# A change to a kernel

A Trainium2 kernel in raw Bass. Each change is traced through the code before it is run; then its result is given, and at the end why.

## The kernel

This version passes the check below. Parts that the changes do not touch are left out, as marked.

~~~python
from contextlib import ExitStack
import numpy as np
import concourse.bass as bass
from concourse import mybir
from concourse.alu_op_type import AluOpType as ALU
ACT = mybir.ActivationFunctionType
AX = mybir.AxisListType
F32 = mybir.dt.float32
F32R = mybir.dt.float32r
BF16 = mybir.dt.bfloat16
SIDE = 16
T = SIDE * SIDE
C = 192
CC = 96
NC = C // CC
HD = 16
NH = C // HD
HPC = CC // HD
P = 128
NG = 3
GH = 4
NPR = 6
DMA_WARM = (9, 30, 22, 20)
AHEAD = 6
NREG = 16
# ... lines 26 to 31 left out
GN_GROUP = C // 32
GN_EPS = 1e-5
LN_EPS = 1e-5
NREL = 2 * SIDE - 1
QK_SCALE = HD ** -0.5
# ... lines 37 to 52 stand in the diff
        XN = sb("XN", [CC, NC, T])
        FL = sb("FL", [CC, NC, T])
        DV = sb("DV", [CC, NC, T])
        SQ = sb("SQ", [CC, NC, T])
        EPS = sb("EPS", [P, 1])
        VE = sb("VE", [CC, T])
        Y0 = sb("Y0", [CC, T])
        YN = sb("YN", [CC, T])
        QF = sb("QF", [CC, NC, T])
        KF = sb("KF", [CC, NC, T])
        QH = sb("QH", [CC, NC, T], F32R)
# ... lines 64 to 75 stand in the diff
        VR = sb("VR", [P, NH, 32])
        PR = sb("PR", [P, NPR, 2 * T])
        PG = [sb(f"PG{i}", [P, T]) for i in range(2)]
        NM = [sb(f"NM{i}", [P, 2, P], F32R) for i in range(2)]
        MT = [sb(f"MT{i}", [P, T], F32R) for i in range(2)]
        U = [sb(f"U{i}", [P, T]) for i in range(2)]
        LD = [sb(f"LD{i}", [P, T]) for i in range(2)]
        RD = [sb(f"RD{i}", [P, T]) for i in range(2)]
        O = [sb(f"O{i}", [P, T]) for i in range(NG)]
        STAT = sb("STAT", [CC, NC, 6])
# ... lines 86 to 92 stand in the diff
        W1 = sb("W1", [CC, NC, FF])
# ... lines 94 to 101 stand in the diff
        HOT = sb("HOT", [P, T])
        MASK = sb("MASK", [P, T])
        BSEL = sb("BSEL", [P, P])
        PCOL = sb("PCOL", [P, 3])
        ABT = sb("ABT", [P, 2, NH])
        ABH = sb("ABH", [P, 2, NH], F32R)
        ABL = sb("ABL", [P, 2, NH])
        ABS = sb("ABS", [P, 3, NH])
        REGT = sb("REGT", [CC, NC, P])
        KRF = sb("KRF", [CC, NC, NREG])
        KRH = sb("KRH", [CC, NC, NREG], F32R)
        KRL = sb("KRL", [CC, NC, NREG], F32R)
# ... lines 114 to 116 left out
        IDR = sb("IDR", [P, P], F32R)
        SELM = sb("SELM", [P, GH, P], F32R)
        SELR = sb("SELR", [P, GH, 32])
        RINGS = [[ps(f"RING{r}{i}", [P, 512]) for i in range(2)] for r in range(2)]
        PA = ps("PA", [P, 512])
        PB = ps("PB", [P, 512])
# ... lines 123 to 132 stand in the diff
                found.append(("e", l, h))
            if l == 1:
                found += [("f", l, m) for m in range(FM // 2)]
# ... lines 136 to 155 stand in the diff
                 ("b1", B1, "b1"), ("wo2", WO[2], "wo2"), ("w3", WQKV[3], "w3"), ("wo3", WO[3], "wo3")]
        names = [f"{name} loaded" for name, _, _ in loads]
        names += ["ident", "backgrounds", "warm", "keys zero", "act chain", "dve chain", "pool chain", "hot rows",
                  "zero rows", "kr psum", "kr f", "kr parts", "kr stack", "vr psum", "vr", "ab cols",
# ... lines 160 to 174 stand in the diff
        signals |= {name: {1: 0} for name in ("kr f", "vr", "hid")}
        names += [name for name in signals if name not in names]
        sems = {name: ctx.enter_context(nc.semaphore(name.replace(" ", "_"))) for name in names}
        def sem(name):
            return sems[name]
        def upto(name, l, count):
            return sems[name], sum(c for k, c in signals[name].items() if k < l) + count
        def loaded(eng, *what):
            for name in what:
                eng.wait_ge(sem(f"{name} loaded"), 16)
        def vec(name, i):
            return VECS[:, VEC[name] + i:VEC[name] + i + 1]
        block = ctx.enter_context(nc.Block())
        @block.sync
        def _(sync):
            def load(wanted):
                for name, tile, src in wanted:
                    dst = tile[:, :, :] if len(tile.shape) == 3 else tile[:, :]
# ... lines 193 to 198 left out
        def _(pool):
# ... lines 200 to 207 left out
            for col in (slice(0, KEY0), slice(REG1, KW)):
                g.memset(KS[:, :, col].bitcast(F32), 0.0).then_inc(sem("keys zero"), 1)
            pool.wait_ge(sem("keys zero"), 2)
            loaded(pool, "vecs")
# ... lines 212 to 227 stand in the diff
                .then_inc(sem("hot rows"), 16)
            for stack in (KS[48:64, :, KEY0:REG1], QS[0][48:64, :, :], QS[1][48:64, :, :]):
                pool.dma_start(stack, a["zeros"]).then_inc(sem("zero rows"), 16)
            def move(l, signal, src, row, done):
                pool.wait_ge(*upto(signal, l, signals[signal][l]))
                stack = KS[row:row + HD, :, KEY0:REG1] if done == "k stack" else QS[l % 2][row:row + HD, :, :]
                pool.dma_start(stack, src[:, :, :]).then_inc(sem(done), 16)
            for l in range(LAYERS):
                if l == 2:
# ... lines 237 to 268 stand in the diff
        def _(act):
            n = [0]
            def link(ins):
                n[0] += 1
                ins.then_inc(sem("act chain"), 1)
                act.wait_ge(sem("act chain"), n[0])
            A = nc.scalar.activation
# ... lines 276 to 281 stand in the diff
                act.wait_ge(*upto("ve", l, 1))
                link(A(GT[:, 1, :], GT[:, 0, :], ACT.Ln))
                A(GT[:, 2, :], GT[:, 1, :], ACT.Exp, scale=-0.5).then_inc(sem("y0"), 1)
            def layer_norm(t):
                for i in range(NC):
                    act.wait_ge(*upto("dev", t, i + 1))
                    A(SQ[:, i, :], DV[:, i, :], ACT.Square).then_inc(sem("sq"), 1)
                act.wait_ge(*upto("ln var psum", t, 1))
                A(Y0[:, :], PB[0:CC, 0:T], ACT.Ln, bias=EPS[0:CC, :]).then_inc(sem("ln ln"), 1)
                act.wait_ge(*upto("ln ln", t, 1))
                A(Y0[:, :], Y0[:, :], ACT.Exp, scale=-0.5).then_inc(sem("ln y0"), 1)
                g, b = ("ln1g", "ln1b") if t == 1 else ("ln3g", "ln3b")
                for i in range(NC):
                    act.wait_ge(*upto("ln t", t, i + 1))
# ... lines 296 to 325 stand in the diff
                    act.wait_ge(*upto("scores", l, GH * (g - 1)))
                A(MT[g % 2][:, :], PA[:, 0:T], ACT.Copy).then_inc(sem("mt"), 1)
            def probs(l, h):
                act.wait_ge(*upto("scores", l, h + 1))
                if h >= NPR:
                    act.wait_ge(*upto("pv", l, h - NPR + 1))
                A(PR[:, h % NPR, :], slot("e", l, h)[:, :], ACT.Exp).then_inc(sem("probs"), 1)
            def reg_probs(l, g):
                act.wait_ge(*upto("reg psum", l, g + 1))
                if g >= 2:
                    act.wait_ge(*upto("pv", l, GH * (g - 1)))
                A(PG[g % 2][:, :], slot("r", l, g)[:, 0:T], ACT.Exp).then_inc(sem("reg probs"), 1)
            def recip(l, g):
# ... lines 339 to 341 left out
                link(A(LD[g % 2][:, :], PC[g % 2][:, T:2 * T], ACT.Ln))
                A(RD[g % 2][:, :], LD[g % 2][:, :], ACT.Exp, scale=-1.0).then_inc(sem("rd"), 1)
            act.preload_act_table_set("natural_log_exp_and_others")
            for l in range(LAYERS):
                rsqrt_gn(l)
# ... lines 347 to 353 stand in the diff
                    act.wait_ge(sem("kr psum"), 1)
                    for i in range(NC):
                        A(KRF[:, i, :], slot("kr", 0, 0)[0:CC, i * NREG:(i + 1) * NREG], ACT.Identity,
                          bias=vec("bk2", i)).then_inc(sem("kr f"), 1)
# ... lines 358 to 376 left out
                            .then_inc(sem("hid"), 1)
                    act.preload_act_table_set("natural_log_exp_and_others")
        @block.vector
        def _(dve):
            n = [0]
            def link(ins):
                n[0] += 1
                ins.then_inc(sem("dve chain"), 1)
                dve.wait_ge(sem("dve chain"), n[0])
            V = nc.vector
            def selectors():
                dve.wait_ge(sem("ident"), 1)
                V.tensor_copy(IDR[:, :], IDF[:, :]).then_inc(sem("idr"), 1)
                V.tensor_copy(SELM[:, :, :], IDF[:, 0:GH, None].to_broadcast([P, GH, P])).then_inc(sem("sels"), 1)
            def reg_selector():
                dve.wait_ge(sem("backgrounds"), 1)
# ... lines 393 to 405 stand in the diff
                link(V.scalar_tensor_tensor(out=ABS[r, 0:2], in0=ABL[r], scalar=PCOL[r, 1:2], in1=ABS[r, 0:2],
                                            op0=ALU.mult, op1=ALU.add))
                V.tensor_tensor(ABS[r, 2], ABS[r, 0], ABS[r, 1], ALU.subtract).then_inc(sem("ab cols"), 1)
            def group_norm(l, dst):
                for i in range(NC):
                    V.bn_stats(STAT[:, i, :], X[:, i, :]).then_inc(sem("channel stats"), 1)
                for i in range(NC):
                    dve.wait_ge(*upto("channel stats", l, i + 1))
                    V.bn_aggr(MS[:, i, :], STAT[:, i, :]).then_inc(sem("channel means"), 1)
                for i in range(NC):
                    dve.wait_ge(*upto("channel means", l, i + 1))
                    V.scalar_tensor_tensor(out=MS[:, i, 1:2], in0=MS[:, i, 0:1], scalar=MS[:, i, 0:1],
                                           in1=MS[:, i, 1:2], op0=ALU.mult, op1=ALU.add)\
                        .then_inc(sem("stats"), 1)
# ... lines 420 to 423 left out
                                       op0=ALU.add, op1=ALU.subtract).then_inc(sem("ve"), 1)
# ... lines 425 to 432 left out
                                    ALU.subtract, ALU.mult).then_inc(sem("xn"), 1)
# ... lines 434 to 449 left out
            def hi_lo(src, hi, lo, src_ready, hi_signal, hi_ready, lo_signal):
                dve.wait_ge(*src_ready)
                V.tensor_copy(hi, src).then_inc(sem(hi_signal), 1)
                dve.wait_ge(*hi_ready)
                V.tensor_tensor(lo, src, hi.bitcast(F32), ALU.subtract).then_inc(sem(lo_signal), 1)
            def rotate(l, dst, plain, swapped, b, bp, ready, done):
# ... lines 456 to 465 left out
                V.tensor_tensor(dst[:, :, :], RF[0][:, :, :], RF[1][:, :, :], ALU.add).then_inc(sem(done), 1)
            def queries_keys(l):
                if l == 1:
                    loaded(dve, "rope")
                    rotate(l, QF, PA, PC[0], "bq1", "bqp", "q psum", "qf")
                    hi_lo(QF[:, :, :], QH[:, :, :], QL[:, :, :], upto("qf", 1, 1), "qh", upto("qh", 1, 1), "ql")
# ... lines 472 to 484 stand in the diff
                                               scalar=vec(f"bk{l}", i), in1=KH[:, i, :].bitcast(F32), op0=ALU.add,
                                               op1=ALU.subtract).then_inc(sem("kl"), 1)
                dve.wait_ge(*upto("v psum", l, 1))
                if l == 0:
                    dve.wait_ge(sem("backgrounds"), 2)
                    loaded(dve, "vb")
                for c in range(2):
                    V.tensor_tensor(VX[:, c, :, 0:HD],
                                    slot("v", l, 0)[:, c * C:(c + 1) * C].rearrange("p (h d) -> p h d", h=NH),
# ... lines 494 to 505 stand in the diff
                    dve.wait_ge(*upto("mt psum", l, g - 1))
                dve.wait_ge(*upto("max psum", l, h + 1))
                n_keys = WINDOW if l == 2 else T
                V.tensor_reduce(NM[g % 2][:, :, h % GH],
                                slot("m", l, h)[:, 0:2 * n_keys].rearrange("p (q k) -> p q k", q=2),
                                AX.X, ALU.max, negate=True).then_inc(sem("max"), 1)
            def unnormalised(l, g):
                dve.wait_ge(*upto("pv", l, GH * (g + 1)))
                if g >= 2:
                    dve.wait_ge(*upto("o", l, g - 1))
                V.tensor_copy(U[g % 2][:, :], PC[g % 2][:, 0:T]).then_inc(sem("u"), 1)
            def normalised(l, g):
# ... lines 518 to 522 left out
                V.tensor_tensor(O[g][:, :], LD[g % 2][:, :], U[g % 2][:, :], ALU.mult).then_inc(sem("o"), 1)
            def registers():
                hi_lo(KRF[:, :, :], KRH[:, :, :], KRL[:, :, :], (sem("kr f"), NC), "kr parts", (sem("kr parts"), 1),
                      "kr parts")
# ... lines 527 to 533 stand in the diff
                    V.tensor_scalar(VR[q, j:NH:GH, 0:HD],
                                    VRB[q, :].rearrange("p (h d) -> p h d", h=NH)[:, j:NH:GH], PCOL[q, 2:3], None,
                                    ALU.mult).then_inc(sem("vr"), 1)
                    V.tensor_copy(VR[q, j:NH:GH, HD:32], PCOL[q, 2:3, None].to_broadcast([32, NG, HD]))\
                        .then_inc(sem("vr"), 1)
            selectors()
            loaded(dve, "x")
            for l in range(LAYERS):
# ... lines 542 to 558 left out
                if l != 1:
                    for i in range(NC):
                        ins = V.scalar_tensor_tensor(out=X[:, i, :], in0=PB[0:CC, i * T:(i + 1) * T],
# ... lines 562 to 581 left out
        def _(pe):
            M = nc.tensor.matmul
# ... lines 584 to 586 left out
            def take(*use):
                if number[use] >= 2:
                    former = uses[RING_OF[use[0]]][number[use] - 2]
                    for name, count in readers(*former):
                        pe.wait_ge(*upto(name, former[1], count))
                return slot(*use)
            def project(psum, w, c0, src, ready, n_ready):
                for m in range(NC):
                    for k in range(NC):
                        pe.wait_ge(ready, n_ready)
                        ins = M(psum[0:CC, m * T:(m + 1) * T], w[:, k, c0 + m * CC:c0 + (m + 1) * CC], src[:, k, :],
                                start=(k == 0), stop=(k == NC - 1))
                return ins
            def relative(l):
                pe.wait_ge(sem("rel b1"), 1)
                pe.wait_ge(sem("rel b2"), 1)
                pe.wait_ge(*upto("q b1", l, 1))
# ... lines 604 to 617 stand in the diff
                for q in range(2):
                    if l == 2:
                        keys = slice(0, WINDOW) if q == 0 else slice(REG1 + NREG - WINDOW, REG1 + NREG)
                    else:
                        keys = slice(KEY0, REG1)
                    n_keys = keys.stop - keys.start
                    ins = M(s[:, q * n_keys:(q + 1) * n_keys], QS[l % 2][:, h, q * P:(q + 1) * P], KS[:, h, keys],
                            start=True, stop=True)
                ins.then_inc(sem("max psum"), 1)
            def turn_maxima(l, g):
                pe.wait_ge(*upto("max", l, GH * (g + 1)))
# ... lines 629 to 633 left out
                for q in range(2):
                    ins = M(PA[:, q * P:(q + 1) * P], NM[g % 2][:, q, :], IDR[:, :], start=True, stop=True)
                ins.then_inc(sem("mt psum"), 1)
            def reg_scores(l, g):
# ... lines 638 to 640 left out
                for j in range(GH):
                    dst = s[32 * j:32 * j + 32, 0:T]
                    M(dst, KS[:, GH * g + j, REG1:KW].bitcast(F32), QS[l % 2][:, GH * g + j, :].bitcast(F32),
                      start=True, stop=False)
                    ins = M(dst, SELR[:, j, :], MT[g % 2][:, :].bitcast(F32), start=False, stop=True)
                ins.then_inc(sem("reg psum"), 1)
            def scores(l, h):
                s = take("e", l, h)
                pe.wait_ge(*upto("mt", l, h // GH + 1))
                for k in range(2):
                    dst = s[:, k * T:(k + 1) * T]
                    M(dst, KS[:, h, KEY0 + k * P:KEY0 + (k + 1) * P], QS[l % 2][:, h, :], start=True, stop=False)
                    ins = M(dst, SELM[:, h % GH, :], MT[h // GH % 2][:, :], start=False, stop=True)
                ins.then_inc(sem("scores"), 1)
            def values(l, h):
# ... lines 656 to 660 left out
                        pe.wait_ge(sem("vr"), 1 + 2 * GH)
# ... lines 662 to 665 left out
                dst = PC[g % 2][32 * j:32 * j + 32, 0:T]
                for k in range(2):
                    ins = M(dst, VX[:, k, h, :], PR[:, h % NPR, k * T:(k + 1) * T], start=(k == 0),
                            stop=(k == 1 and l != 2))
                if l == 2:
                    ins = M(dst, VR[:, h, :], PG[g % 2][:, :], start=False, stop=True)
# ... lines 672 to 678 left out
            def out_project(l, g):
# ... lines 680 to 682 left out
                for m in range(NC):
                    ins = M(PB[0:CC, m * T:(m + 1) * T], WO[l][:, g, m * CC:(m + 1) * CC], O[g][:, :],
# ... lines 685 to 687 left out
            def registers():
                s = take("kr", 0, 0)
                loaded(pe, "w2", "regt")
                pe.wait_ge(sem("k scaled"), 2 + SCALED.index("w2"))
                for m in range(NC):
                    for k in range(NC):
                        ins = M(s[0:CC, m * NREG:(m + 1) * NREG], WQKV[2][:, k, C + m * CC:C + (m + 1) * CC],
# ... lines 695 to 697 left out
                for k in range(NC):
                    ins = M(s[:, 0:C], REGT[:, k, :], WQKV[2][:, k, 2 * C:3 * C], start=(k == 0),
                            stop=(k == NC - 1))
                ins.then_inc(sem("vr psum"), 1)
            def layer_norm(t, free, ready, n_ready):
                pe.wait_ge(ready, n_ready)
                for k in range(NC):
                    ins = M(PA[0:CC, 0:T], ONESC[:, :], FL[:, k, :], start=(k == 0), stop=(k == NC - 1))
                ins.then_inc(sem("ln mean"), 1)
                keep_warm(free, 4)
                for k in range(NC):
                    pe.wait_ge(*upto("sq", t, k + 1))
                    ins = M(PB[0:CC, 0:T], ONESC[:, :], SQ[:, k, :], start=(k == 0), stop=(k == NC - 1))
# ... lines 711 to 716 left out
            for l in range(LAYERS):
                free = take("v", l, 0)[:, :]
                keep_warm(free, 9 if l == 0 else 12)
                if l == 0:
                    loaded(pe, "gavg")
                pe.wait_ge(*upto("stats", l, NC))
                M(PA[0:CC, 0:2 * NC], GAVG[:, :], MS[:, :, :], start=True, stop=True)\
                    .then_inc(sem("gstats"), 1)
# ... lines 725 to 741 stand in the diff
                s = take("v", l, 0)
# ... lines 743 to 749 stand in the diff
                if l == 0:
                    registers()
                    pe.wait_ge(sem("hot rows"), 16)
                    pe.wait_ge(sem("zero rows"), 48)
                    pe.wait_ge(sem("backgrounds"), 4)
                if l == 1:
                    pe.wait_ge(sem("ab rows"), NH)
                if l == 2:
# ... lines 758 to 767 stand in the diff
                turn_maxima(l, 0)
                for_maxima(l, AHEAD - 1)
                for h in range(NH):
                    g, j = h // GH, h % GH
# ... lines 772 to 791 left out
                if l == 1:
# ... lines 793 to 797 left out
                    for m in range(FM // 2):
                        s = take("f", 1, m)
                        for i in range(2):
                            for k in range(NC):
                                c = 2 * m + i
                                ins = M(s[:, i * T:(i + 1) * T], W1[:, k, c * P:(c + 1) * P], XN[:, k, :], start=(k == 0),
                                        stop=(k == NC - 1))
                        ins.then_inc(sem("hid psum"), 1)
                    for c in range(FM):
                        pe.wait_ge(sem("hid"), c + 1)
                        for m in range(NC):
                            ins = M(PA[0:CC, m * T:(m + 1) * T], W2[:, c, m * CC:(m + 1) * CC], hidden(c),
                                    start=(c == 0 and m == 0), stop=(c == FM - 1), skip_group_check=True)
                    ins.then_inc(sem("ff psum"), 1)
def layouts(inp):
# ... lines 813 to 820 stand in the diff
        return v.reshape(NC, CC).T
    def by_quadrant(w):
        padded = np.zeros((NG, GH, 32, C), f32)
        padded[:, :, :HD] = w.reshape(NG, GH, HD, C)
        return np.ascontiguousarray(padded.transpose(1, 2, 0, 3).reshape(P, NG, C))
# ... lines 826 to 846 stand in the diff
              "b2": L["L1_conv_b2"]}
    for name, v in named.items():
        vecs[:, VEC[name]:VEC[name] + NC] = column(v)
# ... lines 850 to 861 stand in the diff
    angle = (place.astype(f32)[:, None] / timescale).astype(f32)
    sin, cos = np.sin(angle).T, np.cos(angle).T
    rope = np.stack([np.repeat(np.concatenate([cos, cos]), HPC, 0), np.repeat(np.concatenate([-sin, sin]), HPC, 0)], 1)
# ... lines 865 to 883 stand in the diff
    for l in range(LAYERS):
        arrays[f"w{l}"] = chunks(wqkv[l])
        arrays[f"wo{l}"] = by_quadrant(wo[l])
    return {name: np.ascontiguousarray(v, dtype=f32) for name, v in arrays.items()}
# ... lines 888 to 898 left out
~~~

## The check

Each version is built for the chip and then run in the instruction-level simulator with its race detector on. The run must end, and the outputs must be finite and agree with the reference within bounds. A version can fail by a data race, a semaphore race, a deadlock, NaN or inf, wrong values, a read of memory that it has not written, or a refusal by the build. The simulator fills memory that was never written with NaN and refuses most reads of bytes that still belong to an earlier tile.

## Change 1, to the kernel above

~~~diff
--- before.py
+++ after.py
@@ -37,16 +37,18 @@
 MASKED = -2.0 ** 100
 LAYERS = 4
 REL_LAYERS = (0, 3)
-TERMS = ((0, 0), (0, 1), (1, 0), (0, 2), (1, 1), (2, 0))
+TERMS = ((0, 0), (0, 1), (1, 2))
+Q2 = NG * P
 VEC = {name: 2 * n for n, name in enumerate(
     [f"bk{l}" for l in range(LAYERS)] + ["bkp"]
     + [f"{v}{l}" for l in range(LAYERS) for v in ("bq", "bo")] + ["bqp", "ln1g", "ln1b", "ln3g", "ln3b", "b2"])}
 SCALED = ("w0", "w2", "w1", "wp", "w3")
-REL_ROWS = {"row h": 64, "row l": 80, "col h": 96, "col l": 112}
 def build(nc, a, out):
     with ExitStack() as ctx:
         def sb(name, shape, dt=F32):
             return ctx.enter_context(nc.sbuf_tensor(name, shape, dt))
+        def key_column(l):
+            return Q2 if l in REL_LAYERS else C
         def ps(name, shape):
             return ctx.enter_context(nc.psum_tensor(name, shape, F32))
         X = sb("X", [CC, NC, T])
@@ -64,12 +66,15 @@
         QL = sb("QL", [CC, NC, T], F32R)
         KH = sb("KH", [CC, NC, T], F32R)
         KL = sb("KL", [CC, NC, T], F32R)
-        QB = sb("QB", [CC, 3, NC, T], BF16)
-        QC = sb("QC", [CC, 3 * NC, SIDE, SIDE], BF16)
-        QR = sb("QR", [CC, NC, T])
+        QD = sb("QD", [P, NG, T])
+        QHL = sb("QHL", [P, NG, T], F32R)
+        QB = sb("QB", [P, 2, NG, T], BF16)
+        QC = sb("QC", [P, 2 * NG, SIDE, SIDE], BF16)
+        QR = sb("QR", [P, NG, T])
+        Q1 = sb("Q1", [64, NG, T], BF16)
         RF = [sb(f"RF{i}", [CC, NC, T]) for i in range(2)]
-        RH = [sb(f"RH{i}", [CC, NC, T], F32R) for i in range(2)]
-        RL = [sb(f"RL{i}", [CC, NC, T], F32R) for i in range(2)]
+        RH = sb("RH", [P, NG, T], F32R)
+        RL = sb("RL", [P, NG, T], F32R)
         QS = [sb(f"QS{i}", [P, NH, T], F32R) for i in range(2)]
         KS = sb("KS", [P, NH, KW], F32R)
         VX = sb("VX", [P, 2, NH, 32])
@@ -86,7 +91,7 @@
         MS = sb("MS", [CC, NC, 2])
         GM = sb("GM", [CC, NC, 2])
         GT = sb("GT", [CC, 6, NC])
-        WQKV = [sb(f"WQKV{l}", [CC, NC, 3 * C]) for l in range(LAYERS)]
+        WQKV = [sb(f"WQKV{l}", [CC, NC, key_column(l) + 2 * C]) for l in range(LAYERS)]
         WP = sb("WP", [CC, NC, 2 * C])
         WO = [sb(f"WO{l}", [P, NG, C]) for l in range(LAYERS)]
         VB = sb("VB", [P, LAYERS, C])
@@ -94,8 +99,9 @@
         W2 = sb("W2", [P, FM, C])
         B1 = sb("B1", [P, FM])
         VECS = sb("VECS", [CC, 2 * len(VEC)])
-        RELT = sb("RELT", [CC, 4, HPC * 32])
-        RELB = sb("RELB", [CC, 3, 4, HPC * 32], BF16)
+        QBIAS = sb("QBIAS", [P, len(REL_LAYERS), NG])
+        RELT = sb("RELT", [P, 4, GH * 32])
+        RELB = sb("RELB", [P, 3, 4, GH * 32], BF16)
         ROPE = sb("ROPE", [CC, 2, T])
         GAVG = sb("GAVG", [CC, CC])
         ONESC = sb("ONESC", [CC, CC])
@@ -123,10 +129,11 @@
         PC = [ps(f"PC{i}", [P, 512]) for i in range(2)]
         def hidden(m):
             return PR[:, m // 2, m % 2 * T:(m % 2 + 1) * T]
-        RING_OF = {"v": 0, "kr": 0, "vr": 0, "m": 0, "r": 1, "e": 1, "f": 1}
+        RING_OF = {"v": 0, "kr": 0, "vr": 0, "m": 0, "q": 1, "r": 1, "e": 1, "f": 1}
         def ring_order(l):
             found = [("v", l, 0)] + ([("kr", 0, 0), ("vr", 0, 0)] if l == 0 else [])
             found += [("m", l, h) for h in range(NH)]
+            found += [("q", l, 0)] if l in REL_LAYERS else []
             for h in range(NH):
                 if l == 2 and h % GH == 0:
                     found.append(("r", l, h // GH))
@@ -136,20 +143,26 @@
             return found
         def readers(kind, l, i):
             return {"v": [("v", 2)], "m": [("max", i + 1)], "e": [("probs", i + 1)], "r": [("reg probs", i + 1)],
-                    "f": [("hid", 2 * i + 2)], "kr": [("kr f", NC)], "vr": [("vr", 1)]}[kind]
+                    "f": [("hid", 2 * i + 2)], "kr": [("kr f", NC)], "q": [("qf", NG)], "vr": [("vr", 1)]}[kind]
         uses = [[], []]
         for l in range(LAYERS):
             for use in ring_order(l):
                 uses[RING_OF[use[0]]].append(use)
         number = {use: n for ring in uses for n, use in enumerate(ring)}
-        def rel_psum(w, i):
+        def rel_psum(w, b):
             if w == 0:
-                return PC[0][0:CC, :].rearrange("p (r k c) -> p k r c", r=SIDE, k=NC)[:, i]
-            return PC[1][0:CC, :].rearrange("p (c k r) -> p k r c", c=SIDE, k=NC)[:, i]
+                return PC[b][0:64, 0:NG * P].rearrange("p (r g c) -> p g r c", r=SIDE // 2, g=NG)
+            return PC[b][64:128, 0:NG * P].rearrange("p (c g r) -> p g r c", c=SIDE // 2, g=NG)
+        def q_psum(l, g):
+            return PA[:, g * T:(g + 1) * T] if g < 2 else slot("q", l, 0)[:, 0:T]
+        def rel_part(tile, w, b):
+            if w == 0:
+                return tile[0:64, :, :].rearrange("p g (b r c) -> p b g r c", b=2, r=SIDE // 2)[:, b]
+            return tile[64:128, :, :].rearrange("p g (r b c) -> p b g r c", r=SIDE, b=2)[:, b]
         def slot(*use):
             return RINGS[RING_OF[use[0]]][number[use] % 2]
         loads = [("x", X, "xT"), ("gavg", GAVG, "gavg"), ("vecs", VECS, "vecs"), ("w0", WQKV[0], "w0"),
-                 ("relt", RELT, "relt"), ("vb", VB, "vb"), ("w2", WQKV[2], "w2"), ("regt", REGT, "regt")]
+                 ("qbias", QBIAS, "qbias"), ("relt", RELT, "relt"), ("vb", VB, "vb"), ("w2", WQKV[2], "w2"), ("regt", REGT, "regt")]
         loads += [("pcol", PCOL, "pcol"), ("bsel", BSEL, "bsel"), ("wo0", WO[0], "wo0"),
                  ("hot", HOT, "hot"), ("abt", ABT, "abt"), ("w1", WQKV[1], "w1"), ("wp", WP, "wp"),
                  ("rope", ROPE, "rope"), ("wo1", WO[1], "wo1"), ("ff1", W1, "ff1"), ("ff2", W2, "ff2"),
@@ -160,15 +173,17 @@
                   "ab rows", "mask rows", "k scaled", "rel b0", "rel r", "rel b1", "rel b2", "idr", "sels",
                   "stored", "hid psum", "hid", "ff psum"]
         signals = {name: {l: count for l in range(LAYERS)} for name, count in {
-            "channel stats": NC, "channel means": NC, "stats": 2, "gstats": 1, "ve": 1, "y0": 1, "xn": 2, "q psum": 1, "k psum": 1, "v psum": 1, "qh": 1,
-            "ql": 1, "q stack": 3 * 16, "k stack": 3 * 16, "max psum": NH, "max": NH, "v": 2, "mt psum": NG, "mt": NG,
+            "channel stats": NC, "channel means": NC, "stats": 2, "gstats": 1, "ve": 1, "y0": 1, "xn": 2, "k psum": 1, "v psum": 1, "qh": 1,
+            "ql": 1, "k stack": 3 * 16, "max psum": NH, "max": NH, "v": 2, "mt psum": NG, "mt": NG,
             "scores": NH, "probs": NH, "pv": NH, "u": NG, "d psum": NG, "rd": NG, "o": NG, "y psum": 1}.items()}
-        signals |= {name: {l: 1 if l == 1 else NC for l in range(LAYERS)} for name in ("qf", "kh", "kl")}
+        signals |= {name: {l: 1 if l == 1 else NC for l in range(LAYERS)} for name in ("kh", "kl")}
+        signals |= {"q psum": {0: NG, 1: 1, 2: 1, 3: NG}, "qf": {0: NG, 1: 1, 2: NC, 3: NG},
+                    "q stack": {0: 2 * 16, 1: 3 * 16, 2: 3 * 16, 3: 2 * 16}}
         signals |= {"kf": {1: 1}}
         signals |= {"x": {l: 3 * NC if l == 1 else NC for l in range(LAYERS)}}
         signals |= {name: {l: count for l in REL_LAYERS} for name, count in {
-            "q b0": 1, "q r": 1, "q b1": 1, "q b2": 1, "q cols": 1, "rel psum": 2, "row h": NC, "col h": NC, "row l": NC,
-            "col l": NC, "rel stack": 4 * 16}.items()}
+            "q b0": 2, "q r": 1, "q b1": 1, "q1": 1, "q b2": 1, "q cols": 2, "rel psum": 2, "rel h": 4, "rel l": 4,
+            "rel stack": 2 * 16}.items()}
         signals |= {name: {t: count for t in (1, 3)} for name, count in {
             "ln mean": 1, "dev": 2, "sq": 2, "ln var psum": 1, "ln ve": 1, "ln ln": 1, "ln y0": 1, "ln t": 2, "ni": 2}.items()}
         signals |= {name: {2: NG} for name in ("reg psum", "reg probs")}
@@ -212,16 +227,15 @@
             key_biases = VECS[:, 0:2 * (LAYERS + 1)]
             g.tensor_scalar(key_biases, key_biases, QK_SCALE, None, ALU.mult).then_inc(sem("k scaled"), 1)
             pool.wait_ge(sem("k scaled"), 1)
-            def scale_keys(name, w):
+            def scale_keys(name, w, first=C):
                 loaded(pool, name)
-                g.tensor_scalar(w[:, :, C:2 * C], w[:, :, C:2 * C], QK_SCALE, None, ALU.mult)\
+                g.tensor_scalar(w[:, :, first:first + C], w[:, :, first:first + C], QK_SCALE, None, ALU.mult)\
                     .then_inc(sem("k scaled"), 1)
                 pool.wait_ge(sem("k scaled"), 2 + SCALED.index(name))
-            scale_keys("w0", WQKV[0])
+            scale_keys("w0", WQKV[0], Q2)
             for n, (tile, value) in enumerate((
                     (SELR[:, :, :], 0.0), (VX[:, :, :, :], 1.0), (NM[0][:, :, :].bitcast(F32), 0.0),
-                    (NM[1][:, :, :].bitcast(F32), 0.0), (ONESC[:, :], 1.0 / C), (EPS[:, :], LN_EPS), (VR[:, :, :], 0.0),
-                    (QS[1][96:128, :, :].bitcast(F32), 0.0))):
+                    (NM[1][:, :, :].bitcast(F32), 0.0), (ONESC[:, :], 1.0 / C), (EPS[:, :], LN_EPS), (VR[:, :, :], 0.0))):
                 g.memset(tile, value).then_inc(sem("backgrounds"), 1)
                 pool.wait_ge(sem("backgrounds"), n + 1)
             pool.dma_start(KS[64:128, :, KEY0:REG1], a["hot"][64:128, None, :].to_broadcast([64, NH, T]))\
@@ -237,32 +251,39 @@
                     pool.wait_ge(*upto("scores", 0, NH))
                     pool.dma_start(QS[0][64:128, :, :], a["mask"][64:128, None, :].to_broadcast([64, NH, T]))\
                         .then_inc(sem("mask rows"), 16)
-                move(l, "qh", QH, 0, "q stack")
-                move(l, "qh", QH, 16, "q stack")
-                move(l, "ql", QL, 32, "q stack")
+                if l in REL_LAYERS:
+                    pool.wait_ge(*upto("qh", l, 1))
+                    pool.dma_start(QS[l % 2][32:48, :, :], QHL[0:64, :, :]).then_inc(sem("q stack"), 16)
+                    pool.wait_ge(*upto("ql", l, 1))
+                    pool.dma_start(QS[l % 2][0:32, :, :], QHL[:, :, :]).then_inc(sem("q stack"), 16)
+                else:
+                    move(l, "qh", QH, 0, "q stack")
+                    move(l, "qh", QH, 32, "q stack")
+                    move(l, "ql", QL, 16, "q stack")
                 move(l, "kh", KH, 0, "k stack")
-                move(l, "kl", KL, 16, "k stack")
-                move(l, "kh", KH, 32, "k stack")
+                move(l, "kh", KH, 16, "k stack")
+                move(l, "kl", KL, 32, "k stack")
                 if l == 0:
                     scale_keys("w2", WQKV[2])
                 if l in REL_LAYERS:
-                    for w, parts in enumerate((("row h", "row l"), ("col h", "col l"))):
-                        for part, src in zip(parts, (RH[w], RL[w])):
-                            move(l, part, src, REL_ROWS[part], "rel stack")
+                    pool.wait_ge(*upto("rel h", l, 4))
+                    pool.dma_start(QS[l % 2][64:96, :, :], RH[:, :, :]).then_inc(sem("rel stack"), 16)
+                    pool.wait_ge(*upto("rel l", l, 4))
+                    pool.dma_start(QS[l % 2][96:128, :, :], RL[:, :, :]).then_inc(sem("rel stack"), 16)
                 if l == 0:
                     pool.wait_ge(sem("ab cols"), 1)
                     loaded(pool, "hot")
                     for h in range(NH):
-                        g.tensor_scalar(QS[1][64:96, h, :], HOT[64:96, :], ABS[64:96, 2, h:h + 1],
-                                        ABS[64:96, 1, h:h + 1], ALU.mult, ALU.add).then_inc(sem("ab rows"), 1)
+                        g.tensor_scalar(QS[1][64:128, h, :], HOT[64:128, :], ABS[64:128, 2, h:h + 1],
+                                        ABS[64:128, 1, h:h + 1], ALU.mult, ALU.add).then_inc(sem("ab rows"), 1)
                         pool.wait_ge(sem("ab rows"), h + 1)
                     scale_keys("w1", WQKV[1])
                     scale_keys("wp", WP)
-                    scale_keys("w3", WQKV[3])
+                    scale_keys("w3", WQKV[3], Q2)
                 if l == 1:
                     pool.wait_ge(sem("kr parts"), 2)
                     for col in (0, REG1):
-                        for row, src in ((0, KRH), (32, KRH), (16, KRL)):
+                        for row, src in ((0, KRH), (16, KRH), (32, KRL)):
                             pool.dma_start(KS[row:row + HD, :, col:col + NREG], src[:, :, :])\
                                 .then_inc(sem("kr stack"), 16)
         @block.scalar
@@ -276,6 +297,7 @@
             def rel_parts():
                 loaded(act, "relt")
                 A(RELB[:, 0], RELT[:, :, :], ACT.Copy).then_inc(sem("rel b0"), 1)
+                A(RELB[0:64, 2], RELT[0:64, :, :], ACT.Copy).then_inc(sem("rel b0"), 1)
                 act.wait_ge(sem("rel r"), 1)
                 A(RELB[:, 1], RELT[:, :, :], ACT.Copy).then_inc(sem("rel b1"), 1)
             def rsqrt_gn(l):
@@ -296,30 +318,41 @@
                     A(XN[:, i, :], SQ[:, i, :], ACT.Identity, bias=vec(b, i), scale=vec(g, i))\
                         .then_inc(sem("ni"), 1)
             def queries_keys(l):
-                if l != 1:
+                if l == 2:
                     act.wait_ge(*upto("q psum", l, 1))
                     for i in range(NC):
-                        A(QF[:, i, :], PA[0:CC, i * T:(i + 1) * T], ACT.Identity, bias=vec(f"bq{l}", i))\
+                        A(QF[:, i, :], PA[0:CC, i * T:(i + 1) * T], ACT.Identity, bias=vec("bq2", i))\
                             .then_inc(sem("qf"), 1)
                 if l in REL_LAYERS:
-                    act.wait_ge(*upto("qf", l, NC))
-                    A(QB[:, 0], QF[:, :, :], ACT.Copy).then_inc(sem("q b0"), 1)
+                    if l == 0:
+                        loaded(act, "qbias")
+                    for g in range(NG):
+                        act.wait_ge(*upto("q psum", l, g + 1))
+                        A(QD[:, g, :], q_psum(l, g), ACT.Identity, bias=QBIAS[:, REL_LAYERS.index(l), g:g + 1])\
+                            .then_inc(sem("qf"), 1)
+                    act.wait_ge(*upto("qf", l, NG))
+                    A(QB[:, 0], QD[:, :, :], ACT.Copy).then_inc(sem("q b0"), 1)
+                    A(QB[64:128, 1], QD[64:128, :, :], ACT.Copy).then_inc(sem("q b0"), 1)
                     act.wait_ge(*upto("q r", l, 1))
-                    A(QB[:, 1], QR[:, :, :], ACT.Copy).then_inc(sem("q b1"), 1)
+                    A(QB[64:128, 0], QR[64:128, :, :], ACT.Copy).then_inc(sem("q b1"), 1)
                 if l != 1:
                     act.wait_ge(*upto("k psum", l, 1))
                     for i in range(NC):
                         A(KH[:, i, :], PB[0:CC, i * T:(i + 1) * T], ACT.Identity, bias=vec(f"bk{l}", i))\
                             .then_inc(sem("kh"), 1)
                 if l in REL_LAYERS:
+                    act.wait_ge(*upto("q b1", l, 1))
+                    A(cols(0), rows(0), ACT.Copy).then_inc(sem("q cols"), 1)
                     act.wait_ge(*upto("q b2", l, 1))
-                    A(QC[:, :, :, :], QB[:, :, :, :].rearrange("p t k (r c) -> p (t k) c r", r=SIDE), ACT.Copy)\
-                        .then_inc(sem("q cols"), 1)
-                    for w, signal in enumerate(("row h", "col h")):
+                    A(cols(1), rows(1), ACT.Copy).then_inc(sem("q cols"), 1)
+                    for w in range(2):
                         act.wait_ge(*upto("rel psum", l, w + 1))
-                        for i in range(NC):
-                            A(RH[w][:, i, :].rearrange("p (r c) -> p r c", r=SIDE), rel_psum(w, i), ACT.Copy)\
-                                .then_inc(sem(signal), 1)
+                        for b in range(2):
+                            A(rel_part(RH, w, b), rel_psum(w, b), ACT.Copy).then_inc(sem("rel h"), 1)
+            def cols(pair):
+                return QC[:, pair * NG:(pair + 1) * NG, :, :]
+            def rows(pair):
+                return QB[:, pair].rearrange("p g (r c) -> p g c r", r=SIDE)
             def maxima(l, g):
                 act.wait_ge(*upto("mt psum", l, g + 1))
                 if g >= 2:
@@ -347,7 +380,7 @@
                 if l == 0:
                     rel_parts()
                 if l == 1:
-                    act.wait_ge(sem("backgrounds"), 8)
+                    act.wait_ge(sem("backgrounds"), 7)
                     layer_norm(1)
                 queries_keys(l)
                 if l == 0:
@@ -393,13 +426,14 @@
                 V.tensor_copy(SELR[:, :, 0:NREG], IDF[:, 0:GH, None].to_broadcast([P, GH, NREG]))\
                     .then_inc(sem("sels"), 1)
             def rel_parts():
-                dve.wait_ge(sem("rel b0"), 1)
+                dve.wait_ge(sem("rel b0"), 2)
                 V.tensor_tensor(RELT[:, :, :], RELT[:, :, :], RELB[:, 0], ALU.subtract).then_inc(sem("rel r"), 1)
                 dve.wait_ge(sem("rel b1"), 1)
-                V.tensor_tensor(RELB[:, 2], RELT[:, :, :], RELB[:, 1], ALU.subtract).then_inc(sem("rel b2"), 1)
+                V.tensor_tensor(RELB[64:128, 2], RELT[64:128, :, :], RELB[64:128, 1], ALU.subtract)\
+                    .then_inc(sem("rel b2"), 1)
             def bias_cols():
                 loaded(dve, "abt", "pcol")
-                r = slice(64, 96)
+                r = slice(64, 128)
                 link(V.tensor_copy(ABH[r], ABT[r]))
                 link(V.tensor_tensor(ABL[r], ABT[r], ABH[r].bitcast(F32), ALU.subtract))
                 link(V.tensor_scalar(ABS[r, 0:2], ABH[r].bitcast(F32), PCOL[r, 0:1], None, ALU.mult))
@@ -472,13 +506,20 @@
                     rotate(l, KF, PB, PC[1], "bk1", "bkp", "k psum", "kf")
                     hi_lo(KF[:, :, :], KH[:, :, :], KL[:, :, :], upto("kf", 1, 1), "kh", upto("kh", 1, 1), "kl")
                 else:
-                    if l in REL_LAYERS:
-                        dve.wait_ge(*upto("q b0", l, 1))
-                        V.tensor_tensor(QR[:, :, :], QF[:, :, :], QB[:, 0], ALU.subtract).then_inc(sem("q r"), 1)
-                    hi_lo(QF[:, :, :], QH[:, :, :], QL[:, :, :], upto("qf", l, NC), "qh", upto("qh", l, 1), "ql")
-                    if l in REL_LAYERS:
-                        dve.wait_ge(*upto("q b1", l, 1))
-                        V.tensor_tensor(QB[:, 2], QR[:, :, :], QB[:, 1], ALU.subtract).then_inc(sem("q b2"), 1)
+                    if l == 2:
+                        hi_lo(QF[:, :, :], QH[:, :, :], QL[:, :, :], upto("qf", l, NC), "qh", upto("qh", l, 1), "ql")
+                    else:
+                        dve.wait_ge(*upto("qf", l, NG))
+                        V.tensor_copy(QHL[:, :, :], QD[:, :, :]).then_inc(sem("qh"), 1)
+                        dve.wait_ge(*upto("q b0", l, 2))
+                        V.tensor_tensor(QR[:, :, :], QD[:, :, :], QB[:, 0], ALU.subtract).then_inc(sem("q r"), 1)
+                        dve.wait_ge(*upto("q r", l, 1))
+                        V.tensor_copy(Q1[:, :, :], QR[0:64, :, :]).then_inc(sem("q1"), 1)
+                        dve.wait_ge(*upto("q1", l, 1))
+                        V.tensor_tensor(QB[0:64, 1], QR[0:64, :, :], Q1[:, :, :], ALU.subtract)\
+                            .then_inc(sem("q b2"), 1)
+                        V.tensor_tensor(QHL[64:128, :, :], QD[64:128, :, :], QHL[64:128, :, :].bitcast(F32),
+                                        ALU.subtract).then_inc(sem("ql"), 1)
                     dve.wait_ge(*upto("kh", l, NC))
                     for i in range(NC):
                         V.scalar_tensor_tensor(out=KL[:, i, :], in0=PB[0:CC, i * T:(i + 1) * T],
@@ -494,12 +535,11 @@
                                     VB[:, l, :].rearrange("p (h d) -> p h d", h=NH), ALU.add)\
                         .then_inc(sem("v"), 1)
                 if l in REL_LAYERS:
-                    for w, parts in enumerate((("row h", "row l"), ("col h", "col l"))):
-                        dve.wait_ge(*upto(parts[0], l, NC))
-                        for i in range(NC):
-                            V.tensor_tensor(RL[w][:, i, :].rearrange("p (r c) -> p r c", r=SIDE), rel_psum(w, i),
-                                            RH[w][:, i, :].bitcast(F32).rearrange("p (r c) -> p r c", r=SIDE),
-                                            ALU.subtract).then_inc(sem(parts[1]), 1)
+                    for w in range(2):
+                        for b in range(2):
+                            dve.wait_ge(*upto("rel h", l, 2 * w + b + 1))
+                            V.tensor_tensor(rel_part(RL, w, b), rel_psum(w, b), rel_part(RH, w, b).bitcast(F32),
+                                            ALU.subtract).then_inc(sem("rel l"), 1)
             def maximum(l, h):
                 g = h // GH
                 if g >= 2 and h % GH == 0:
@@ -527,7 +567,7 @@
                 dve.wait_ge(sem("vr psum"), 1)
                 V.tensor_tensor(VRB[:, :], slot("vr", 0, 0)[:, 0:C], VB[:, 2, :], ALU.add).then_inc(sem("vr"), 1)
                 dve.wait_ge(sem("vr"), 1)
-                dve.wait_ge(sem("backgrounds"), 8)
+                dve.wait_ge(sem("backgrounds"), 7)
                 loaded(dve, "pcol")
                 for j in range(GH):
                     q = slice(32 * j, 32 * j + 32)
@@ -604,14 +644,15 @@
                 pe.wait_ge(*upto("q b2", l, 1))
                 for w in range(2):
                     if w == 1:
-                        pe.wait_ge(*upto("q cols", l, 1))
+                        pe.wait_ge(*upto("q cols", l, 2))
                     table = 2 * REL_LAYERS.index(l) + w
                     for i in range(SIDE):
-                        for t, (tp, qp) in enumerate(TERMS):
-                            lhsT = RELB[:, tp, table, (SIDE - 1 - i) * HPC:(NREL - i) * HPC]
-                            q = QB[:, qp, :, i * SIDE:(i + 1) * SIDE] if w == 0 else QC[:, qp * NC:(qp + 1) * NC, i, :]
-                            ins = M(PC[w][0:CC, i * 2 * SIDE:(i + 1) * 2 * SIDE].rearrange("p (k c) -> p k c", k=NC),
-                                    lhsT, q, start=(t == 0), stop=(t == len(TERMS) - 1))
+                        out = PC[i // 8][64 * w:64 * w + 64, i % 8 * NG * SIDE:(i % 8 + 1) * NG * SIDE]
+                        for t, (qp, tp) in enumerate(TERMS):
+                            lhsT = RELB[:, tp, table, (SIDE - 1 - i) * GH:(NREL - i) * GH]
+                            q = QB[:, qp, :, i * SIDE:(i + 1) * SIDE] if w == 0 else QC[:, qp * NG:(qp + 1) * NG, i, :]
+                            ins = M(out.rearrange("p (g c) -> p g c", g=NG), lhsT, q, start=(t == 0),
+                                    stop=(t == len(TERMS) - 1))
                     ins.then_inc(sem("rel psum"), 1)
             def for_maxima(l, h):
                 s = take("m", l, h)
@@ -725,17 +766,26 @@
                 keep_warm(free, 8)
                 ready = upto("xn", l, NC)
                 if l == 1:
-                    pe.wait_ge(sem("backgrounds"), 8)
+                    pe.wait_ge(sem("backgrounds"), 7)
                     layer_norm(1, free, *ready)
                     ready = upto("ni", 1, NC)
                 loaded(pe, f"w{l}")
-                last = project(PA, WQKV[l], 0, XN, *ready)
-                if l == 1:
-                    loaded(pe, "wp")
-                    last = project(PC[0], WP, 0, XN, *ready)
-                last.then_inc(sem("q psum"), 1)
+                if l in REL_LAYERS:
+                    for g in range(NG):
+                        dst = q_psum(l, g) if g < 2 else take("q", l, 0)[:, 0:T]
+                        for k in range(NC):
+                            pe.wait_ge(*ready)
+                            ins = M(dst, WQKV[l][:, k, g * P:(g + 1) * P], XN[:, k, :], start=(k == 0),
+                                    stop=(k == NC - 1))
+                        ins.then_inc(sem("q psum"), 1)
+                else:
+                    last = project(PA, WQKV[l], 0, XN, *ready)
+                    if l == 1:
+                        loaded(pe, "wp")
+                        last = project(PC[0], WP, 0, XN, *ready)
+                    last.then_inc(sem("q psum"), 1)
                 pe.wait_ge(sem("k scaled"), 2 + SCALED.index("wp" if l == 1 else f"w{l}"))
-                last = project(PB, WQKV[l], C, XN, *ready)
+                last = project(PB, WQKV[l], key_column(l), XN, *ready)
                 if l == 1:
                     last = project(PC[1], WP, C, XN, *ready)
                 last.then_inc(sem("k psum"), 1)
@@ -743,7 +793,7 @@
                 for c in range(2):
                     for k in range(NC):
                         ins = M(s[:, c * C:(c + 1) * C], XN[:, k, c * P:(c + 1) * P],
-                                WQKV[l][:, k, 2 * C:3 * C], start=(k == 0), stop=(k == NC - 1))
+                                WQKV[l][:, k, key_column(l) + C:key_column(l) + 2 * C], start=(k == 0), stop=(k == NC - 1))
                 ins.then_inc(sem("v psum"), 1)
                 if l in REL_LAYERS:
                     relative(l)
@@ -758,10 +808,10 @@
                     pe.wait_ge(sem("mask rows"), 16)
                     pe.wait_ge(sem("kr stack"), 6 * 16)
                 keep_warm(take("m", l, 0)[:, :], DMA_WARM[l])
-                pe.wait_ge(*upto("q stack", l, 48))
+                pe.wait_ge(*upto("q stack", l, signals["q stack"][l]))
                 pe.wait_ge(*upto("k stack", l, 48))
                 if l in REL_LAYERS:
-                    pe.wait_ge(*upto("rel stack", l, 64))
+                    pe.wait_ge(*upto("rel stack", l, 32))
                 for h in range(AHEAD - 1):
                     for_maxima(l, h)
                     keep_warm(PB[:, :], 2 if h else 0)
@@ -813,8 +863,10 @@
     f32 = np.float32
     heads = np.arange(NH)
     order = np.arange(C).reshape(HPC, NC, HD).transpose(1, 2, 0).reshape(C)
-    def qk_order(w):
-        return np.concatenate([w[..., order], w[..., C + order], w[..., 2 * C:]], -1)
+    order2 = np.arange(C).reshape(GH, NG, HD).transpose(1, 2, 0).reshape(NG, 64)
+    def qk_order(l, w):
+        q = w[..., np.tile(order2, (1, 2)).reshape(Q2)] if l in REL_LAYERS else w[..., order]
+        return np.concatenate([q, w[..., C + order], w[..., 2 * C:]], -1)
     def chunks(w):
         return np.ascontiguousarray(w.reshape(NC, CC, -1).transpose(1, 0, 2))
     def column(v):
@@ -826,21 +878,22 @@
     def swapped(w):
         return w.reshape(*w.shape[:-1], NH, 2, HD // 2)[..., ::-1, :].reshape(w.shape)
     def toeplitz(rel):
-        t = np.zeros((HD, HPC, 32, HPC), f32)
-        for r in range(HPC):
-            t[:, r, :NREL, r] = rel[:NREL][::-1].T
-        return t.reshape(CC, HPC * 32)
+        t = np.zeros((2, HD, GH, 32, GH), f32)
+        for j in range(GH):
+            t[:, :, j, :NREL, j] = rel[:NREL][::-1].T
+        return t.reshape(P, GH * 32)
     L = {k: np.asarray(v) for k, v in inp.items()}
     wqkv = [L["L0_conv_qkv_w"], np.concatenate([L["L1_conv_wq"], L["L1_conv_wk"], L["L1_conv_wv"]], 1),
             L["L2_conv_qkv_w"].T, L["L3_conv_qkv_w"].T]
     bqkv = [L["L0_conv_qkv_b"], np.concatenate([L["L1_conv_bq"], L["L1_conv_bk"], L["L1_conv_bv"]]),
             L["L2_conv_qkv_b"], L["L3_conv_qkv_b"]]
-    wqkv = [qk_order(w) for w in wqkv]
-    bqkv = [qk_order(b) for b in bqkv]
+    wqkv = [qk_order(l, w) for l, w in enumerate(wqkv)]
+    bqkv = [qk_order(l, b) for l, b in enumerate(bqkv)]
     wo = [L["L0_conv_proj_w"], L["L1_conv_wo"], L["L2_conv_out_w"].T, L["L3_conv_proj_w"].T]
     bo = [L["L0_conv_proj_b"], L["L1_conv_bo"], L["L2_conv_out_b"], L["L3_conv_proj_b"]]
     vecs = np.zeros((CC, 2 * len(VEC)), f32)
-    named = {f"b{v}{l}": (bqkv[l][n * C:(n + 1) * C]) for l in range(LAYERS) for n, v in enumerate("qk")}
+    named = {f"bk{l}": bqkv[l][-2 * C:-C] for l in range(LAYERS)}
+    named |= {f"bq{l}": bqkv[l][:C] for l in (1, 2)}
     named |= {f"bo{l}": bo[l] for l in range(LAYERS)}
     named |= {"bqp": swapped(L["L1_conv_bq"])[order], "bkp": swapped(L["L1_conv_bk"])[order], "ln1g": L["L1_conv_ln1_g"],
               "ln1b": L["L1_conv_ln1_b"], "ln3g": L["L1_conv_ln3_g"], "ln3b": L["L1_conv_ln3_b"],
@@ -850,12 +903,12 @@
     place = np.arange(T)
     row, col, k = place // SIDE, place % SIDE, np.arange(SIDE)[:, None]
     hot = np.zeros((P, T), f32)
-    hot[64:80] = hot[80:96] = row == k
-    hot[96:112] = hot[112:128] = col == k
+    hot[64:80] = hot[96:112] = row == k
+    hot[80:96] = hot[112:128] = col == k
     first = np.clip(np.arange(SIDE) - 3, 0, SIDE - 7)
     mask = np.zeros((P, T), f32)
     mask[64:80] = np.where((k >= first[row]) & (k < first[row] + 7), 0, MASKED)
-    mask[96:112] = np.where((k >= first[col]) & (k < first[col] + 7), 0, MASKED)
+    mask[80:96] = np.where((k >= first[col]) & (k < first[col] + 7), 0, MASKED)
     angles = HD // 4
     timescale = np.concatenate([f32(10000.0) ** (f32(2) * np.arange(angles, dtype=f32) / f32(HD)),
                                 np.full(HD // 2 - angles, np.inf, f32)]).astype(f32)
@@ -865,19 +918,20 @@
     group = np.arange(CC) // GN_GROUP
     pcol = np.zeros((P, 3), f32)
     pcol[64:80, 0] = 1
-    pcol[80:96, 1] = 1
+    pcol[96:112, 1] = 1
     pcol[:, 2] = np.arange(P) % 32 < NREG
     bsel = np.zeros((P, P), f32)
     for j in range(GH):
         bsel[32 * j + HD, 32 * j:32 * j + 32] = 1
     abt = np.zeros((P, 2, NH), f32)
-    abt[64:96] = L["L1_conv_attn_biases"].T
+    abt[64:128] = L["L1_conv_attn_biases"].T
     regt = np.zeros((CC, NC, GH, 32), f32)
     regt[:, :, :, :NREG] = chunks(L["L2_conv_registers"].T)[:, :, None, :]
     arrays = {"xT": chunks(L["x"].reshape(T, C).T), "vecs": vecs, "gavg": (group[:, None] == group) / f32(GN_GROUP),
               "pcol": pcol, "relt": np.stack([toeplitz(L[f"L{l}_conv_rel_pos_{v}"]) for l in REL_LAYERS for v in "hw"], 1),
               "hot": hot, "zeros": np.zeros((HD, NH, T), f32), "mask": mask, "abt": abt, "bsel": bsel, "rope": rope, "regt": regt.reshape(CC, NC, P),
-              "vb": np.broadcast_to(np.stack([b[2 * C:] for b in bqkv]), (P, LAYERS, C)),
+              "qbias": np.stack([bqkv[l][:Q2].reshape(NG, P).T for l in REL_LAYERS], 1),
+              "vb": np.broadcast_to(np.stack([b[-C:] for b in bqkv]), (P, LAYERS, C)),
               "wp": chunks(np.concatenate([swapped(L["L1_conv_wq"])[:, order], swapped(L["L1_conv_wk"])[:, order]], 1)),
               "ff1": chunks(L["L1_conv_w1"]), "ff2": L["L1_conv_w2"].reshape(FM, P, C).transpose(1, 0, 2),
               "b1": L["L1_conv_b1"].reshape(FM, P).T}
~~~

### Trace

1. Hunks in order.
 - TERMS drops to three (q part, table part) pairs. Q2=384, and key_column is introduced.
 - QD, QHL, QB, QC, QR, Q1, RH and RL become 128-partition (Q1: 64) tiles over NG=3. WQKV[0] and WQKV[3] widen to 768 columns. QBIAS is added; RELT and RELB are reshaped.
 - Ring 1 gains use "q". rel_psum, q_psum and rel_part are new or rewritten.
 - Signals: "q psum" and "qf" are 3 in layers 0 and 3, "q b0" 2, "q cols" 2, "rel h" and "rel l" 4, "rel stack" 32, "q stack" 32 or 48.
 - Pool: the QS[1] memset goes (backgrounds 8 to 7), stack rows are reordered, and ab rows cover 64:128.
 - ACT, DVE and PE follow the new layout. The host arrays hot, mask and pcol are permuted, abt widens to rows 64:128, relt is reshaped, and qbias is added.

2. Does the query order match the stack DMA? `order2` reshapes to (GH, NG, HD) and transposes, so partition d*4+j of group g holds head j*3+g, dim d. The DMA `QS[l % 2][32:48, :, :], QHL[0:64, :, :]` walks (d, j, g, t) into (d, h, t) with h=3j+g. The element counts are both 16*12*256. `QHL[:, :, :]` into rows 0:32 puts copy 0 (high) at 0:16 and copy 1 (low) at 16:32. Keys are kh, kh, kl, so the sum is qh·kh + ql·kh + qh·kl. Layers 1 and 2 put ql at 16 and qh at 32, and the register columns use KRH, KRH, KRL. These agree.

3. Do three terms replace six?
 - QB[:,0] becomes (q0 | q1) after `A(QB[64:128, 0], QR[64:128, :, :], ACT.Copy)`; QB[:,1] is (q2 | q0).
 - RELB is (r0|r0), (r1|r1), (r0|r2).
 - The pairs give q0r0+q1r0, q0r1+q1r1, q2r0+q0r2, which is all six.
 - The overwrite of QB[64:128,0] waits "q r", which DVE raises after reading it.

4. Relative PSUM by hand. lhsT is 16*4=64 columns and rhs is [128,3,16], so N=48. i=0 writes PC[0] columns 0:48, i=7 writes 336:384, and i=8 starts PC[1] at 0. w=1 uses partitions 64:128. Output partition is k*4+j with value rel[15+i-k]. rel_psum and rel_part give p g r c on both sides, 8 rows per bank for w=0 and 8 columns for w=1. RH's 128 partitions are (w,k,j), landing in QS 64:80 row and 80:96 col. RL lands in 96:128. hot and mask use the same rows, and pcol selects 64:80 and 96:112.

5. Bank sharing in that stage: after "rel psum" 1, ACT reads PC[b][0:64] while PE writes PC[b][64:128]. Those are different quadrants, which the Trainium skill's PSUM page says may be accessed at once. DVE on (w,b) waits `2 * w + b + 1`, while ACT has moved to the other bank, or to other quadrants. No overlap arises there.

6. DVE same-engine reads. QHL is written by tensor_copy (inc "qh"), then read by the last subtract with no wait on "qh". Between them stand QR, Q1 and QB operations with waits on "q r" and "q1". The VectorE queue is strict FIFO, and the Trainium skill's VectorE page reports that one intervening operation removes the stale read. Q1 waits "q r", and the QB subtract waits "q1". Pairs of SBUF inputs start in the same quadrant (0 or 64).

7. Operand forms: rel_part and rel_psum have three free dims on ACT and DVE; tensor_tensor takes three 3-D patterns. Growth of SBUF is about 7 KiB; the total cannot be formed because FF, KW and FM are in omitted lines.

8. Ring use "q": in layer 0 it is number 0 of ring 1, so e1 (number 2) waits readers ("qf", 3). In layer 3 the former user is an "e" use of layer 2, guarded by "probs". PE takes "q" before any "e" of the layer, matching ring_order. No cycle shows: ACT needs only "q psum", "q r", "k psum" and "q b2" in an order the other engines reach without it.

9. Now the projection itself: PA serves g=0 at columns 0:256 and g=1 at 256:512, fp32. 256*4=1 KiB each, so both lie in the single 2 KiB bank PA, all four quadrants. PE runs `for g in range(NG)`, with `ins.then_inc(sem("q psum"), 1)` after each g. Before g=1 the only wait is `pe.wait_ge(*ready)`, which is "xn" and already met.

10. ACT waits `upto("q psum", l, g + 1)`. In layer 0, value 1 arrives after g=0's second matmul, and ACT then reads `PA[:, 0:256]` with ACT.Identity. PE goes straight on to g=1's two matmuls into PA[:,256:512]. Does anything hold PE until "qf" 1, or ACT until "q psum" 2? PE's loop has no wait on "qf", and ACT's count for g=0 is 1. The QBIAS load may delay ACT in layer 0 but gives no order, and layer 3 has no load at all. The read and the write are therefore unordered in one bank and the same quadrants.

11. Do disjoint columns excuse this? The PSUM page says a TensorE write against a ScalarE read on one bank and quadrant raises PSUM_COLLISION even at disjoint columns, and asks for guarding by bank × quadrant. The replaced code signalled "q psum" once, after the whole of `project(PA, ...)`. Reads of KH and KL are likewise split by waiting "kh" to NC before DVE touches PB. g=2 sits in a ring bank, and g=1's read meets no later PE write to PA before turn_maxima.

12. Remaining places.
 - backgrounds waits of 7 match seven memsets.
 - QS[1][64:128] is now wholly written by ab rows, with zeros where PCOL is zero.
 - Column offsets: scale_keys uses Q2 for w0 and w3. Values are at key_column+C, and VB takes b[-C:].
 - qbias stacks to [128,2,3].
 - abt widens rows 64:96 to 64:128; the earlier [32,2,NH] fit suggests a broadcast over rows, which still holds.

13. Weighing: values, counts and layouts close. The one fault is the ACT read of PA group 0 against PE's write of group 1 in the same bank, unordered in layers 0 and 3. It is met early in layer 0 if the detector judges PSUM by bank. If it judges by bytes alone, the version would pass. Forecast: a PSUM bank conflict reported as a data race.

Verdict before the run: it fails with a data race (chance of passing: 38 in 100).

### Result

The version failed with a data race.

~~~text
PsumBankConflict: PSUM bank conflict (core 0): Activation READ(PA) and the earlier PE WRITE(PA) both use PSUM bank 4, partitions 0-31, and nothing orders them: the earlier instruction is PE instruction #22 and engine Activation is only synchronized with PE instructions through #20.
Prior Instruction I-1053 :  PE Matmult wait:S[xn]>=2 out=[dt.float32@PA_set+256:[[512, 128], [1, 256]]] in=[dt.float32@XN_set+256:[[512, 96], [1, 256]], dt.float32@WQKV0_set+896:[[1536, 96], [1, 128]]] start_tensor_calc=False stop_tensor_calc=True tile_size=(128, 128) tile_position=(0, 0)  update:S[q_psum]++1
Current Instruction I-229 : ACT Activation wait:S[q_psum]>=1 out=[dt.float32@QD_set:[[768, 128], [1, 256]]] in=[dt.float32@PA_set:[[512, 128], [1, 256]], dt.float32@QBIAS_set:[[6, 128], [1, 1]], 1, 0] func=ActivationFunctionType.Identity  update:S[qf]++1
~~~

## Trying a fix

Steps 9 to 11 found this fault. The message's PE #22 is group 1's closing matmul into `PA_set+256`; Activation reads `PA_set` after `S[q_psum]>=1`, synchronized through #20. Count 2 must precede the first read; k, ring and relative reads show no second such overlap.

~~~diff
--- before.py
+++ after.py
@@ -328,5 +328,5 @@
                         loaded(act, "qbias")
                     for g in range(NG):
-                        act.wait_ge(*upto("q psum", l, g + 1))
+                        act.wait_ge(*upto("q psum", l, max(g + 1, 2)))
                         A(QD[:, g, :], q_psum(l, g), ACT.Identity, bias=QBIAS[:, REL_LAYERS.index(l), g:g + 1])\
                             .then_inc(sem("qf"), 1)
~~~

ACT now reads PA only after group 1's last matmul, and group 2 writes a ring bank, so no later projection write meets either read. PE needs nothing from ACT between its first two groups, so no cycle arises, and no count or space changes. The remaining risk is a later fault never reached: the concurrent halves of PC, the permuted relative terms, or a wait in left-out lines. The traced counts and layouts agree, so passing is likelier. Chance of passing: 80 in 100.

The patched version passed the check.

The check passed, which confirms that ordering the first ACT read behind both PA groups closes the reported conflict; this patched version was not run on a chip. The patch cures the fault. It gives up the overlap of ACT's group 0 read with PE's group 1 matmuls and keeps the rest of the change. No try guessed at left-out lines.

## Why change 1 failed

The deciding rule is that accesses of two engines to one PSUM bank and quadrant need an order even where their columns are disjoint. The message applies it, and it comes from the Trainium skill's PSUM page. By that page a chip is harmed too whenever the two overlap in time. Before the change, "q psum" rose once, after the whole of `project(PA, ...)`, so ACT's reads followed every projection write to PA.

The trace in hindsight. The forecast was right, and steps 9 to 11 decided it. One detail is wrong: step 8 says that ACT needs "only" four signals, but `queries_keys` also waits on "rel psum", among others; its finding of no cycle stands, since the patched version ran to its end. Recounted: 48 columns per relative matmul, seven memsets, six products from three terms, and about 7 KiB of SBUF growth (7192 bytes) all hold. Step 13 left open whether the detector judges "by bytes alone"; the message settles that it judges by bank and partitions. Step 12's "suggests a broadcast over rows" for abt is a guess from a shape not printed; the patched version passes with that line unchanged.

To carry over. When a change splits one completion signal into one per group, check whether the groups share a PSUM bank and a 32-partition quadrant of it: if they do, a reader of the first group on another engine must also be ordered against the TensorE write of the next, even at disjoint columns.
